# A change to a kernel

A Trainium2 kernel in raw Bass. Each change is traced through the code before it is run; then its result is given, and at the end why.

## The inputs

From the reference program:

~~~python
kernel_name = 'mk_conv_seq_d2_conv_nchw256_258f44'
~~~

The reference program's inputs, by name, type and shape:

~~~text
x: float32 [4, 256, 64, 64]
L0_conv_theta_w: float32 [128, 256]
L0_conv_theta_b: float32 [128]
L0_conv_phi_w: float32 [128, 256]
L0_conv_phi_b: float32 [128]
L0_conv_g_w: float32 [128, 256]
L0_conv_g_b: float32 [128]
L0_conv_w_w: float32 [256, 128]
L0_conv_w_b: float32 [256]
L0_conv_gamma: float32 [256]
L0_conv_beta: float32 [256]
L1_conv_theta_w: float32 [32, 256]
L1_conv_theta_b: float32 [32]
L1_conv_phi_w: float32 [32, 256]
L1_conv_phi_b: float32 [32]
L1_conv_g_w: float32 [128, 256]
L1_conv_g_b: float32 [128]
L1_conv_out_w: float32 [256, 128]
L1_conv_out_b: float32 [256]
L1_conv_gamma: float32 [1]
~~~

## The kernel

This version passes the check below. Parts that the changes do not touch are left out, as marked.

~~~python
from contextlib import ExitStack
import concourse.bass as bass
from concourse import mybir
F32 = mybir.dt.float32
F32R = mybir.dt.float32r
ALU = mybir.AluOpType
ACT = mybir.ActivationFunctionType
AX = mybir.AxisListType
P = 128
B, C, HW = 4, 256, 4096
W_IMG = 64
KT = C // P
CH = 512
NC = HW // CH
NP = B * NC
TL = CH // P
J = HW // 4
JC = J // P
D = C // 8
DV = C // 2
W1 = 2 * D + DV
PCH = CH // 4
NS = NP * TL
LEAD = 11
AHEAD = 2 * TL
LAG = 2
# ... lines 27 to 44 stand in the diff
STAGES = 7
def nonlocal_then_attention(nc, xT_in, x, wpgT, wt, wtT, wwT, ww, ew, woT, bgB, cols, eye, out):
    with ExitStack() as ctx:
        def sb(name, shape, dt=F32):
# ... lines 49 to 66 stand in the diff
        gpool = sb("gpool", [P, GPRING, PCH])
        graw = sb("graw", [P, PCH])
        gT = sb("gT", [P, 2, 2, JC, DV], F32R)
        tp = sb("tp", [2 * D, CH])
# ... lines 71 to 75 left out
        oh = sb("oh", [P, CH], F32R)
        ol = sb("ol", [P, CH], F32R)
        ostage = sb("ostage", [P, KT, CH])
# ... lines 79 to 85 stand in the diff
        nmax = sb("nmax", [P, 2, TL])
        den = sb("den", [P, 2, TL])
        lnden = sb("lnden", [P, TL])
        shift = sb("shift", [P, TL])
        shift_r = sb("shift_r", [P, TL], F32R)
# ... lines 91 to 97 stand in the diff
        scr_w = nc.dram_tensor("scr_w", [2, P, W_SET], F32)
        xin = [sem(f"xin{i}") for i in range(XRING)]
        consts = sem("consts")
        tr_hi = sem("tr_hi")
        tr_lo = sem("tr_lo")
# ... lines 103 to 106 left out
        gram_mm = sem("gram_mm")
# ... lines 108 to 117 left out
        bias_mm = sem("bias_mm")
        bias_ev = sem("bias_ev")
        w_mm = sem("w_mm")
        w_sum = sem("w_sum")
# ... lines 122 to 133 stand in the diff
        phi_pool = sem("phi_pool")
        phi_hi = sem("phi_hi")
# ... lines 136 to 139 left out
        g_mm = sem("g_mm")
        g_raw = sem("g_raw")
        g_bias = sem("g_bias")
        gt_mm = sem("gt_mm")
        gt_hi = sem("gt_hi")
        gt_lo = sem("gt_lo")
        wo_done = sem("wo_done")
# ... lines 147 to 156 left out
        sh_mm = sem("sh_mm")
        sh_ev = sem("sh_ev")
# ... lines 159 to 167 left out
        y_mm = sem("y_mm")
        y_ev = sem("y_ev")
        stored = sem("stored")
        x_v = x.rearrange("b (k p) n -> b p k n", p=P)
        xT_v = xT_in.rearrange("b (c p t) k -> b c p t k", c=NC, p=P)
        out_v = out.rearrange("b (k p) n -> b p k n", p=P)
# ... lines 174 to 180 stand in the diff
        wt_s, wwT_s, wo_s, bgB_s = cst(O_WT, 256), cst(O_WWT, 256), cst(O_WO, 256), cst(O_BGB, P)
        e_s, t1_s, vt_s, evt_s, mrep_s = (kk(mid(o, n)) for o, n in ((O_E, 512), (O_T1, 256), (O_VT, 256), (O_EVT, 256), (O_MREP, 256)))
        gb_s, mn_s, f_s, tsum_s = mid(O_GB, P), mid(O_MN, P), mid(O_F, P), mid(O_TSUM, C)
# ... lines 184 to 189 left out
        def s1_s(b):
            return mid(O_S1 + 512 * (b % 2), 512)
        def hl_s(b):
# ... lines 193 to 207 stand in the diff
            for n in range(NP):
                b, c = divmod(n, NC)
                if n >= XRING:
                    m = n - XRING
                    sp.wait_ge(tr_lo, m + 1)
                    if c in POOL_CHUNKS:
                        sp.wait_ge(acc_done, NC * (m // NC) + c + 1)
# ... lines 215 to 220 stand in the diff
                    sp.wait_ge(xs_lo, p - 1)
                sp.dma_start(xstage[:, p % 2], x_v[b, :, :, c * CH:(c + 1) * CH]).then_inc(xst[p % 2], 16)
            def save_tp(p):
                b, c = divmod(p, NC)
                sp.wait_ge(th_lo, p + 1)
                sp.dma_start(scr_theta[p, 0:D], tph[0:D].bitcast(F32)).then_inc(tp_saved, 16)
                sp.dma_start(scr_theta[p, D:2 * D], tpl[0:D].bitcast(F32)).then_inc(tp_saved, 16)
                sp.wait_ge(phi_lo, p + 1)
                sp.dma_start(scr_phi[b, 0, :, c * PCH:(c + 1) * PCH], phh[D:2 * D].bitcast(F32)).then_inc(tp_saved, 16)
                sp.dma_start(scr_phi[b, 1, :, c * PCH:(c + 1) * PCH], phl[D:2 * D].bitcast(F32)).then_inc(tp_saved, 16)
            def load_theta(m):
                if m >= TH4:
                    sp.wait_ge(e2_mm, TL * (m - TH4 + 1))
                sp.wait_ge(tp_saved, 64 * (m + 1))
                sp.dma_start(theta4[0:2 * D, m % TH4].bitcast(F32), scr_theta[m]).then_inc(th4[m % TH4], 16)
                sp.dma_start(theta4[2 * D:3 * D, m % TH4].bitcast(F32), scr_theta[m, 0:D]).then_inc(th4[m % TH4], 16)
            def load_phi(b):
                sp.wait_ge(tp_saved, 64 * NC * (b + 1))
                if b >= 2:
                    sp.wait_ge(e2_mm, TL * NC * (b - 1))
                for q in range(3):
                    sp.dma_start(phi4[D * q:D * (q + 1), b % 2].bitcast(F32), scr_phi[b, q // 2]).then_inc(ph4, 16)
            def row_shift(m):
                sp.wait_ge(sh_ev, m + 1)
                sp.dma_start(scr_shift[m], shiftT[:]).then_inc(sh_saved, 16)
                sp.wait_ge(sh_saved, 16 * (m + 1))
                sp.dma_start(theta4[3 * D:3 * D + 2, m % TH4].bitcast(F32),
                             scr_shift[m].rearrange("(h r) n -> h (r n)", h=2)).then_inc(sh_row[m % TH4], 16)
            load_x(0)
            load_x(1)
# ... lines 251 to 286 stand in the diff
            nc.gpsimd.memset(smc(S_ONE), 1.0 / HW).then_inc(ones_set, 1)
            pool.wait_ge(ones_set, 1)
            nc.gpsimd.memset(phi4[3 * D:3 * D + 2].bitcast(F32), 1.0).then_inc(one_rows, 1)
            pool.wait_ge(one_rows, 1)
            for n in range(NP):
                b, c = divmod(n, NC)
                if c == 1:
                    pool.wait_ge(xin[(n - 1) % XRING], 16 * ((n - 1) // XRING + 1))
                    pool.wait_ge(xin[n % XRING], 16 * (n // XRING + 1))
                    if b >= 2:
                        pool.wait_ge(tsum, b - 1)
                    nc.gpsimd.tensor_tensor(acc(b), xt_in[:, (n - 1) % XRING], xt_in[:, n % XRING], ALU.add).then_inc(acc_done, 2)
                elif c in POOL_CHUNKS and c > 1:
                    pool.wait_ge(xin[n % XRING], 16 * (n // XRING + 1))
                    pool.wait_ge(acc_done, NC * b + (2 if c == 3 else c if c != 6 else 5))
# ... lines 302 to 313 stand in the diff
                nc.gpsimd.tensor_scalar(tph[0:D], tp[0:D], 1.0, 1.0, ALU.mult, ALU.mult).then_inc(th_hi, 1)
            def theta_lo(p):
                pool.wait_ge(th_hi, p + 1)
                nc.gpsimd.tensor_tensor(tpl[0:D], tp[0:D], tph[0:D], ALU.subtract).then_inc(th_lo, 1)
            def bias_g(p):
                pool.wait_ge(g_raw, p + 1)
                if p >= GPRING:
                    pool.wait_ge(gt_mm, p - GPRING + 1)
                b = p // NC
                nc.gpsimd.tensor_scalar(gpool[:, p % GPRING], graw[:], smc(S_BG + b), 0.0, ALU.add, ALU.add).then_inc(g_bias, 1)
            def probs_hi(s):
                pool.wait_ge(ex2, s + 1)
                if s >= 2:
                    pool.wait_ge(pv_mm, s - 1)
# ... lines 328 to 361 stand in the diff
                    act.wait_ge(mid_ev, STAGES * (b - 2) + 1)
                for m in range(KT):
                    ins = nc.scalar.activation(kk(hl_s(b))[:, m], psum[:, 4 + 2 * (b % 2) + m, 256:512], ACT.Copy, scale=1.0 / HW)
# ... lines 365 to 398 stand in the diff
                if p >= 1:
                    act.wait_ge(th_lo, p)
# ... lines 401 to 412 stand in the diff
                if r == 0 and m >= 2:
                    act.wait_ge(ln_done, m - 1)
                nc.scalar.activation(psum[:, B_E1:B_E1 + 2], psum[:, B_E1:B_E1 + 2], ACT.Exp, bias=nmax[:, m % 2, r:r + 1],
                                     accum_out=den[:, m % 2, r:r + 1]).then_inc(ex1, 1)
                if r == TL - 1:
                    act.wait_ge(ex1, e + 1)
                    if m >= 1:
                        act.wait_ge(sh_all, m)
                    nc.scalar.activation(lnden[:], den[:, m % 2], ACT.Ln).then_inc(ln_done, 1)
            def exponent2(s):
# ... lines 423 to 425 left out
                nc.scalar.activation(expT[:, s % 2], psum[:, B_E2:B_E2 + 2], ACT.Exp).then_inc(ex2, 1)
            def attn_hi(t):
                act.wait_ge(pv_mm, TL * (t + 1))
                if t >= 1:
                    act.wait_ge(y_mm, KT * t)
                nc.scalar.copy(oh[:], psum[:, B_O]).then_inc(o_hi, 1)
            act.wait_ge(variance, 1)
            nc.scalar.activation(smc(S_RT, 2), smc(S_VAR, 2), ACT.Sqrt).then_inc(root, 1)
            nc.scalar.add_instruction(mybir.InstLoadActFuncSet(name=nc.get_next_instruction_name(), act_func_set_id=EXP_LN_SET))
            split_hi(0)
# ... lines 436 to 467 stand in the diff
                nc.tensor.matmul(o, wh, vh, start=start, stop=False)
                nc.tensor.matmul(o, wl, vh, start=False, stop=False)
                return nc.tensor.matmul(o, wh, vl, start=False, stop=stop)
            def gram(n):
                b, c = divmod(n, NC)
                pe.wait_ge(tr_lo, n + 1)
                if c == 0 and b >= 2:
# ... lines 475 to 482 stand in the diff
                o, o2 = psum[:, 2 * (i % 2)], psum[:, 2 * (i % 2) + 1]
                if i == 0:
                    pe.wait_ge(consts, 16 * N_CONST)
# ... lines 486 to 536 left out
            for m in range(KT):
                nc.tensor.transpose(psum[:, B_E1, m * P:(m + 1) * P], sw_s[:, m], ident[:])
# ... lines 539 to 550 stand in the diff
                else:
                    pe.wait_ge(w_sum, b)
# ... lines 553 to 614 stand in the diff
                if r == 0:
                    pe.wait_ge(th4[m % TH4], 32 * (m // TH4 + 1))
                    if m % NC == 0:
                        pe.wait_ge(ph4, 48 * (b + 1))
                if e >= 1:
                    pe.wait_ge(ex1, e)
                else:
                    pe.wait_ge(w_sum, B)
                for h in range(2):
                    ins = nc.tensor.matmul(psum[:, B_E1 + h], theta4[0:3 * D, m % TH4, r * P:(r + 1) * P],
                                           phi4[0:3 * D, b % 2, h * CH:(h + 1) * CH], start=True, stop=True)
                ins.then_inc(e1_mm, 1)
            def energies2(s):
# ... lines 628 to 631 left out
                if s >= 1:
# ... lines 633 to 638 stand in the diff
                ins.then_inc(e2_mm, 1)
            def attend(s):
                t, q = divmod(s, TL)
                b = t // NC
                pe.wait_ge(pt_lo, s + 1)
                if q == 0:
                    if t >= 1:
                        pe.wait_ge(o_lo, t)
                    if t % NC == 0:
                        pe.wait_ge(gt_lo, NC * (b + 1))
                for jj in range(2):
                    ins = split_product(psum[:, B_O], gT[:, b % 2, 0, 2 * q + jj], gT[:, b % 2, 1, 2 * q + jj],
# ... lines 651 to 703 stand in the diff
            steps = [0]
# ... lines 705 to 713 left out
            def pixel_sum(b):
# ... lines 715 to 718 left out
                nc.vector.tensor_reduce(tsum_s, acc(b).rearrange("p t c -> p c t"), AX.X, ALU.add).then_inc(tsum, 1)
            def image_result(b, stage):
# ... lines 721 to 726 stand in the diff
                        ts(mrep_s[:, k], ident[:], 0.0, smc(S_M + 2 * b + k), ALU.mult, ALU.add)
                    ins = tt(mid(O_E, 512), o2, s1_s(b), ALU.add)
# ... lines 729 to 744 left out
                else:
                    for m in range(KT):
                        ins = nc.vector.tensor_tensor_reduce(out=ef[:, O_JUNK + m * P:O_JUNK + (m + 1) * P], in0=o[:, m * P:(m + 1) * P],
# ... lines 748 to 758 stand in the diff
                    gram_sum(b - 1)
# ... lines 760 to 762 left out
                if c == DVE_CHUNKS[1]:
                    m = n - DVE_CHUNKS[1] + DVE_CHUNKS[0]
                    tt(dacc_s, xt_in[:, m % XRING], xt_in[:, n % XRING], ALU.add).then_inc(dacc, 1)
# ... lines 766 to 813 left out
            cp(su_s, psum[:, B_E1, 0:EW]).then_inc(su_ev, 1)
            def weight_sum(b):
                dve.wait_ge(w_mm, b + 1)
                tt(t32(b).rearrange("p (k n) -> p k n", k=KT), psum[:, B_E1:B_E1 + 2, 0:EW], ew_s, ALU.add).then_inc(w_sum, 1)
            def weight_lo(b):
                dve.wait_ge(w_hi, b + 1)
                ta, tb = kk(wmid(b, W_TA, KT * P)), kk(wmid(b, W_TB, KT * P))
# ... lines 821 to 829 stand in the diff
            then(ts(mid(O_GWO, C), wo_s, vc[:, V_G:V_G + 1], None, ALU.mult))
            then(cp(woh[:], mid(O_GWO, C)))
# ... lines 832 to 838 stand in the diff
                    dve.wait_ge(tp_saved, 64 * p)
                nc.vector.tensor_reduce(phip[D:2 * D].rearrange("p (r c) -> p r c", c=W_IMG // 2),
# ... lines 841 to 843 left out
                cp(phh[D:2 * D], phip[D:2 * D]).then_inc(phi_hi, 1)
                dve.wait_ge(phi_hi, p + 1)
                tt(phl[D:2 * D], phip[D:2 * D], phh[D:2 * D], ALU.subtract).then_inc(phi_lo, 1)
            def pool_g(p):
                dve.wait_ge(g_mm, p + 1)
# ... lines 849 to 864 stand in the diff
                if m >= 2 and r == 0:
                    dve.wait_ge(ex1, TL * (m - 1))
                    dve.wait_ge(sh_all, m - 1)
                nc.vector.tensor_reduce(nmax[:, m % 2, r:r + 1], psum[:, B_E1:B_E1 + 2], AX.XY, ALU.max, negate=True).then_inc(mx, 1)
            def make_shift(m):
                dve.wait_ge(ln_done, m + 1)
                tt(shift[:], nmax[:, m % 2], lnden[:], ALU.subtract).then_inc(sh_all, 1)
                dve.wait_ge(sh_all, m + 1)
                cp(shift_r[:], shift[:]).then_inc(sh_hi, 1)
                dve.wait_ge(sh_hi, m + 1)
                if m >= 1:
                    dve.wait_ge(sh_mm, m)
                cp(shift2[:, 0], shift_r[:])
                tt(shift2[:, 1], shift[:], shift_r[:], ALU.subtract).then_inc(sh_two, 1)
            def shift_out(m):
# ... lines 880 to 939 stand in the diff
    from concourse.bass_utils import run_bass_kernel_spmd
# ... lines 941 to 955 left out
        "wpgT": tiles(np.concatenate([a("L0_conv_phi_w"), a("L0_conv_g_w")]).T),
        "wt": a("L0_conv_theta_w"),
        "wtT": tiles(a("L0_conv_theta_w").T),
        "wwT": np.ascontiguousarray(a("L0_conv_w_w").T),
        "ww": tiles(a("L0_conv_w_w")),
        "ew": tiles(np.concatenate([np.eye(C, dtype=f), w1T], 1)),
# ... lines 962 to 975 left out
~~~

## The check

Each version is built for the chip and then run in the instruction-level simulator with its race detector on. The run must end, and the outputs must be finite and agree with the reference within bounds. A version can fail by a data race, a semaphore race, a deadlock, NaN or inf, wrong values, a read of memory that it has not written, or a refusal by the build. The simulator fills memory that was never written with NaN and refuses most reads of bytes that still belong to an earlier tile.

## Change 1, to the kernel above

~~~diff
--- before.py
+++ after.py
@@ -27,18 +27,21 @@
 BN_EPS = 1e-5
 EXP_LN_SET = 6
 XRING = 8
-X1RING = 16
-GPRING = 5
+XTR = 4
+XSR = LEAD + 2
+GPRING = 4
 TH4 = 4
-O_ACC, O_DACC, O_TSUM, O_S1, O_HL = 8192, 10240, 11264, 11520, 12544
-O_E, O_T1, O_GB, O_MN, O_VT, O_EVT, O_F, O_MREP, O_END = \
-    13568, 14080, 14336, 14464, 14592, 14848, 15104, 15232, 15488
-O_T32, O_GWO = 8192, 10240
+O_ACC, O_DACC, O_TSUM, O_S1, O_HL = 12288, 14336, 15360, 15616, 16640
+O_E, O_T1, O_GB, O_MN, O_VT, O_EVT, O_F, O_MREP, O_CST = \
+    17664, 18176, 18432, 18560, 18688, 18944, 19200, 19328, 19584
+O_T32, O_GWO = 12288, 14336
+O_WPG, O_WT, O_WTT, O_WWT, O_WW, O_EW, O_WO, O_BGB, O_END = \
+    [O_CST + o for o in (0, 512, 768, 1024, 1280, 1536, 2432, 2688, 2816)]
 O_V, O_SU, O_SW, O_JUNK = 0, 1040, 1488, 1744
-O_WPG, O_WT, O_WTT, O_WWT, O_WW, O_EW, O_WO, O_BGB, O_CEND = 0, 512, 768, 1024, 1280, 1536, 2432, 2688, 2816
 EW = C + W1
 XG = C + DV
-W_H, W_L, W_TA, W_TB, W_SET = 0, KT * XG, 2 * KT * XG, 2 * KT * XG + KT * P, 2 * KT * XG + 2 * KT * P
+W_XH, W_XL, W_GH, W_GL, W_TA, W_TB, W_SET = 0, KT * C, 2 * KT * C, 2 * KT * C + KT * DV, 2 * KT * XG, 2 * KT * XG + KT * P, 2 * KT * XG + 2 * KT * P
+W_X = W_GH
 S_M, S_TB, S_Q, S_CW, S_WB, S_CB, S_MU, S_DEV, S_VAR, S_S, S_D, S_FB, S_BT, S_BG, S_GB, S_RT, S_AM, S_ONE, S_W = \
     0, 8, 16, 24, 40, 48, 56, 58, 66, 68, 70, 78, 86, 90, 94, 96, 98, 106, 107
 V_BT, V_WB, V_GAM, V_BETA, V_BO, V_BTP, V_BG, V_G, V_BP, V_W = 0, 1, 3, 5, 7, 9, 10, 11, 12, 13
@@ -49,18 +52,18 @@
             return ctx.enter_context(nc.sbuf_tensor(name, shape, dt))
         def sem(name):
             return ctx.enter_context(nc.semaphore(name))
-        with nc.sbuf_tensor("first", [P, X1RING * KT * CH], F32) as first:
+        with nc.sbuf_tensor("first", [P, XSR * 2 * KT * CH], F32) as first:
             pass
-        x1f = sb("x1f", [P, X1RING * KT * CH])
-        x1 = x1f[:, :].rearrange("p (s k n) -> p s k n", s=X1RING, k=KT)
-        xt_in = first[:, :].rearrange("p (s t c) -> p s t c", s=X1RING, t=TL)
+        with nc.sbuf_tensor("first_r", [P, XSR * 2 * KT * CH], F32R) as first_r:
+            pass
+        xs = sb("xs", [P, XSR, 2, KT, CH], F32R)
+        xt_in = first[:, 0:XRING * KT * CH].rearrange("p (s t c) -> p s t c", s=XRING, t=TL)
         xstage = sb("xstage", [P, 2, KT, CH])
-        xsf = sb("xsf", [P, 2 * 2 * KT * CH], F32R)
-        xs = xsf[:, :].rearrange("p (a h k n) -> p a h k n", a=2, h=2, k=KT)
-        xT = xsf[:, :].rearrange("p (a t h c) -> p a t h c", a=2, t=TL, h=2)
         ef = sb("ef", [P, 2 * 2 * CH])
         expT = ef[:, :].rearrange("p (a j n) -> p a j n", a=2, j=2)
         ptf = sb("ptf", [P, 2 * 2 * 2 * CH], F32R)
+        xT_half = [m.rearrange("p (a t h c) -> p a t h c", a=2, t=TL, h=2)
+                   for m in (ptf[:, :], first_r[:, XRING * KT * CH:XRING * KT * CH + 2 * 2 * KT * CH])]
         pT = ptf[:, :].rearrange("p (a h j n) -> p a h j n", a=2, h=2, j=2)
         theta4 = sb("theta4", [P, TH4, CH], F32R)
         phi4 = sb("phi4", [P, 2, J], F32R)
@@ -79,7 +82,6 @@
         wset = sb("wset", [P, 2, W_SET], F32R)
         woh = sb("woh", [P, C], F32R)
         wol = sb("wol", [P, C], F32R)
-        cf = sb("cf", [P, O_CEND])
         ident = sb("ident", [P, P])
         sm = sb("sm", [P, S_W])
         vc = sb("vc", [P, V_W])
@@ -91,7 +93,7 @@
         shift2 = sb("shift2", [P, 2, TL])
         shiftT = sb("shiftT", [2 * TL, P])
         psum = ctx.enter_context(nc.psum_tensor("psum", [P, 8, 512], F32))
-        B_E2, B_E1, B_O, B_X1, B_TG, B_Y = 0, 2, 4, 5, 6, 7
+        B_E2, B_E1, B_O, B_TG, B_Y = 0, 2, 4, 5, 6
         scr_theta = nc.dram_tensor("scr_theta", [NP, 2 * D, CH], F32)
         scr_phi = nc.dram_tensor("scr_phi", [B, 2, D, J], F32)
         scr_shift = nc.dram_tensor("scr_shift", [NP, 2 * TL, P], F32)
@@ -122,12 +124,12 @@
         w_hi = sem("w_hi")
         w_lo = sem("w_lo")
         w_saved = sem("w_saved")
-        w_back = sem("w_back")
+        wx_back = sem("wx_back")
+        wp_back = sem("wp_back")
         xst = [sem(f"xst{i}") for i in range(2)]
         xs_hi = sem("xs_hi")
         xs_lo = sem("xs_lo")
-        x1_mm = sem("x1_mm")
-        x1_ev = sem("x1_ev")
+        xp_mm = sem("xp_mm")
         th_mm = sem("th_mm")
         th_half = sem("th_half")
         th_sum = sem("th_sum")
@@ -174,7 +176,7 @@
         def mid(off, n):
             return first[:, off:off + n]
         def cst(off, n):
-            return cf[:, off:off + n]
+            return first[:, off:off + n]
         def kk(ap):
             return ap.rearrange("p (k n) -> p k n", k=KT)
         wpg_s, wtT_s, ww_s, ew_s = kk(cst(O_WPG, 512)), kk(cst(O_WTT, 256)), kk(cst(O_WW, 256)), kk(cst(O_EW, KT * EW))
@@ -193,15 +195,28 @@
             return mid(O_HL + 512 * (b % 2), 512)
         def t32(b):
             return mid(O_T32 + KT * EW * (b % 2), KT * EW)
+        def xT(n):
+            return xT_half[n % XTR // 2][:, n % 2]
         def smc(off, n=1, parts=P):
             return sm[0:parts, off:off + n]
         def wmid(b, off, n):
             if b < 2:
                 return wset[:, b, off:off + n]
             return ptf[:, (b - 2) * W_SET + off:(b - 2) * W_SET + off + n]
-        N_CONST = 10
+        const_loads = ((ident[:], eye), (vc[:], cols), (cst(O_WPG, 512), wpgT), (cst(O_WTT, 256), wtT), (cst(O_BGB, P), bgB),
+                       (cst(O_WT, 256), wt), (cst(O_WWT, 256), wwT), (cst(O_WW, 256), ww), (cst(O_EW, KT * EW), ew),
+                       (cst(O_WO, 256), woT))
+        N_CONST = len(const_loads)
         POOL_CHUNKS = (0, 1, 3, 4, 6, 7)
         DVE_CHUNKS = (2, 5)
+        def theta_bank(p):
+            return B_TG if p >= LEAD else B_E2 + p % 2
+        def g_bank(p):
+            return B_TG if p >= LEAD else B_Y + p % 2
+        def early(p):
+            first = NC + 1
+            each = AHEAD // (LEAD - first)
+            return range(each * (p - first), each * (p - first + 1)) if p >= first else range(0)
         block = ctx.enter_context(nc.Block())
         @block.sync
         def _(sp):
@@ -215,6 +230,8 @@
                     else:
                         sp.wait_ge(dacc, m // NC + 1)
                 sp.dma_start(xt_in[:, n % XRING], xT_v[b, c]).then_inc(xin[n % XRING], 16)
+                if n >= 2 and n - 2 < N_CONST:
+                    sp.dma_start(*const_loads[n - 2]).then_inc(consts, 16)
             def load_x(p):
                 b, c = divmod(p, NC)
                 if p >= 2:
@@ -251,36 +268,39 @@
             for p in range(LEAD):
                 load_x(p + 2)
                 save_tp(p)
+                if p == NC - 1:
+                    load_phi(0)
+                    for m in range(3):
+                        load_theta(m)
                 if p == 5:
                     sp.wait_ge(w_lo, B)
                     sp.dma_start(scr_w.rearrange("a p n -> p a n"),
                                  ptf[:, 0:2 * W_SET].bitcast(F32).rearrange("p (a n) -> p a n", a=2)).then_inc(w_saved, 16)
-            load_phi(0)
-            for m in range(3):
-                load_theta(m)
             row_shift(0)
             for t in range(NP + 2):
                 p = t + LEAD
+                if t >= 2:
+                    b, c = divmod(t - 2, NC)
+                    sp.wait_ge(y_ev, KT * (t - 1))
+                    sp.dma_start(out_v[b, :, :, c * CH:(c + 1) * CH], ostage[:]).then_inc(stored, 16)
                 if p + 2 < NP:
                     load_x(p + 2)
                 if t + 3 < NP:
                     if (t + 3) % NC == 0:
                         load_phi((t + 3) // NC)
                     load_theta(t + 3)
+                for b in (2, 3):
+                    if t == (0 if b == 2 else NC * (b - 1) - LEAD + 1):
+                        sp.wait_ge(w_saved, 16)
+                        sp.wait_ge(g_mm, NC * (b - 1))
+                        sp.dma_start(wset[:, b % 2, W_X:W_SET].bitcast(F32), scr_w[b - 2, :, W_X:W_SET]).then_inc(wp_back, 16)
+                    if t == NC * (b - 1) + 1:
+                        sp.wait_ge(xp_mm, KT * NC * (b - 1))
+                        sp.dma_start(wset[:, b % 2, 0:W_X].bitcast(F32), scr_w[b - 2, :, 0:W_X]).then_inc(wx_back, 16)
                 if t + 1 < NP:
                     row_shift(t + 1)
                 if p < NP:
                     save_tp(p)
-                for b in (2, 3):
-                    if t == (0 if b == 2 else NC * (b - 1) - LEAD + 1):
-                        sp.wait_ge(w_saved, 16)
-                        sp.wait_ge(g_mm, NC * (b - 1))
-                        sp.wait_ge(x1_mm, KT * NC * (b - 1))
-                        sp.dma_start(wset[:, b % 2].bitcast(F32), scr_w[b - 2]).then_inc(w_back, 16)
-                if 1 <= t <= NP:
-                    b, c = divmod(t - 1, NC)
-                    sp.wait_ge(y_ev, KT * t)
-                    sp.dma_start(out_v[b, :, :, c * CH:(c + 1) * CH], ostage[:]).then_inc(stored, 16)
             sp.wait_ge(stored, 16 * NP)
         @block.gpsimd
         def _(pool):
@@ -302,12 +322,13 @@
                     nc.gpsimd.tensor_tensor(acc(b), acc(b), xt_in[:, n % XRING], ALU.add).then_inc(acc_done, 2 if c - 1 in DVE_CHUNKS else 1)
             def split_hi(p):
                 pool.wait_ge(xst[p % 2], 16 * (p // 2 + 1))
-                pool.wait_ge(g_mm, p - 1)
-                pool.wait_ge(x1_mm, KT * (p - 1))
-                nc.gpsimd.tensor_scalar(xs[:, p % 2, 0], xstage[:, p % 2], 1.0, 1.0, ALU.mult, ALU.mult).then_inc(xs_hi, 1)
+                if p >= XSR:
+                    pool.wait_ge(xp_mm, KT * (p - XSR + 1))
+                nc.gpsimd.tensor_scalar(xs[:, p % XSR, 0], xstage[:, p % 2], 1.0, 1.0, ALU.mult, ALU.mult).then_inc(xs_hi, 1)
             def split_lo(p):
                 pool.wait_ge(xs_hi, p + 1)
-                nc.gpsimd.tensor_tensor(xs[:, p % 2, 1], xstage[:, p % 2], xs[:, p % 2, 0], ALU.subtract).then_inc(xs_lo, 1)
+                pool.wait_ge(xs_lo, p)
+                nc.gpsimd.tensor_tensor(xs[:, p % XSR, 1], xstage[:, p % 2], xs[:, p % XSR, 0], ALU.subtract).then_inc(xs_lo, 1)
             def theta_hi(p):
                 pool.wait_ge(th_sum, p + 1)
                 pool.wait_ge(tp_saved, 64 * p)
@@ -328,34 +349,26 @@
                 if s == 0:
                     pool.wait_ge(w_saved, 16)
                 nc.gpsimd.tensor_scalar(pT[:, s % 2, 0], expT[:, s % 2], 1.0, 1.0, ALU.mult, ALU.mult).then_inc(pt_hi, 1)
-            split_lo(0)
             for p in range(LEAD):
-                if p + 1 < LEAD:
-                    split_lo(p + 1)
-                else:
-                    split_hi(p + 1)
-                    split_lo(p + 1)
                 theta_lo(p)
                 bias_g(p)
+            split_hi(LEAD)
+            split_lo(LEAD)
             for s in range(NS):
                 t, q = divmod(s, TL)
                 p = t + LEAD
                 probs_hi(s)
-                if q == 0 and p + 1 < NP:
+                if q == 0 and 1 <= t and p - 1 < NP:
+                    bias_g(p - 1)
+                if q == 2 and p + 1 < NP:
                     split_hi(p + 1)
-                if q == 1 and p + 1 < NP:
-                    split_lo(p + 1)
-                if q == 2 and p < NP:
+                if q == 3 and p < NP:
                     theta_hi(p)
                     theta_lo(p)
-                if q == 3 and p < NP:
-                    bias_g(p)
+                if q == 3 and p + 1 < NP:
+                    split_lo(p + 1)
         @block.scalar
         def _(act):
-            for dst, src in ((ident[:], eye), (cst(O_WPG, 512), wpgT), (cst(O_WT, 256), wt), (cst(O_WTT, 256), wtT),
-                             (cst(O_WWT, 256), wwT), (cst(O_WW, 256), ww), (cst(O_EW, KT * EW), ew), (cst(O_WO, 256), woT),
-                             (cst(O_BGB, P), bgB), (vc[:], cols)):
-                act.dma_start(dst, src).then_inc(consts, 16)
             def gram_out(b):
                 act.wait_ge(gram_mm, NC * (b + 1))
                 if b >= 2:
@@ -365,34 +378,32 @@
                 ins.then_inc(gram_hl, 1)
             for n in range(NP):
                 act.wait_ge(xin[n % XRING], 16 * (n // XRING + 1))
-                if n >= 2:
-                    act.wait_ge(gram_mm, n - 1)
-                nc.scalar.copy(xT[:, n % 2, :, 0], xt_in[:, n % XRING]).then_inc(tr_hi, 1)
+                if n >= XTR:
+                    act.wait_ge(gram_mm, n - XTR + 1)
+                nc.scalar.copy(xT(n)[:, :, 0], xt_in[:, n % XRING]).then_inc(tr_hi, 1)
                 if n % NC == 0 and n > 0:
                     gram_out(n // NC - 1)
             gram_out(B - 1)
             def split_hi(p):
                 act.wait_ge(xst[p % 2], 16 * (p // 2 + 1))
-                if p >= 2:
-                    act.wait_ge(g_mm, p - 1)
-                    act.wait_ge(x1_mm, KT * (p - 1))
-                else:
+                if p < 2:
                     act.wait_ge(gram_mm, NP)
-                nc.scalar.copy(xs[:, p % 2, 0], xstage[:, p % 2]).then_inc(xs_hi, 1)
+                if p == 6:
+                    act.wait_ge(w_lo, B)
+                    act.wait_ge(wo_done, 1)
+                nc.scalar.copy(xs[:, p % XSR, 0], xstage[:, p % 2]).then_inc(xs_hi, 1)
             def theta_hi(p):
                 act.wait_ge(th_sum, p + 1)
                 if p >= 1:
                     act.wait_ge(tp_saved, 64 * p)
                 nc.scalar.copy(tph[0:D], tp[0:D]).then_inc(th_hi, 1)
-            def x1_out(p, m):
-                b = p // NC
-                act.wait_ge(x1_mm, KT * p + m + 1)
-                if p >= X1RING:
-                    act.wait_ge(y_ev, KT * (p - X1RING) + KT)
-                if p == 8 and m == 0:
-                    act.wait_ge(w_lo, B)
-                nc.scalar.activation(x1[:, p % X1RING, m], psum[:, B_X1], ACT.Identity,
-                                     bias=smc(S_FB + 2 * b + m)).then_inc(x1_ev, 1)
+            def y_out(t, m):
+                b = t // NC
+                act.wait_ge(y_mm, KT * t + m + 1)
+                if m == 0 and t >= 1:
+                    act.wait_ge(stored, 16 * t)
+                nc.scalar.activation(ostage[:, m], psum[:, B_Y + m], ACT.Identity,
+                                     bias=smc(S_FB + 2 * b + m)).then_inc(y_ev, 1)
             def theta_out(p):
                 b = p // NC
                 act.wait_ge(th_mm, p + 1)
@@ -401,12 +412,13 @@
                     act.wait_ge(phi_pool, p)
                 else:
                     act.wait_ge(bias_ev, 1)
-                nc.scalar.activation(tp[:], psum[0:2 * D, B_TG], ACT.Identity,
+                nc.scalar.activation(tp[:], psum[0:2 * D, theta_bank(p)], ACT.Identity,
                                      bias=smc(S_BT + b, 1, 2 * D)).then_inc(th_half, 1)
             def weight_hi(b):
                 act.wait_ge(w_sum, b + 1)
                 nc.scalar.copy(kk(wmid(b, W_TA, KT * P))[:, :, 0:2 * D], kk(t32(b))[:, :, XG:EW])
-                nc.scalar.copy(kk(wmid(b, W_H, KT * XG)), kk(t32(b))[:, :, 0:XG]).then_inc(w_hi, 1)
+                nc.scalar.copy(kk(wmid(b, W_GH, KT * DV)), kk(t32(b))[:, :, C:XG])
+                nc.scalar.copy(kk(wmid(b, W_XH, KT * C)), kk(t32(b))[:, :, 0:C]).then_inc(w_hi, 1)
             def exponent1(e):
                 m, r = divmod(e, TL)
                 act.wait_ge(mx, e + 1)
@@ -436,32 +448,29 @@
             weight_hi(0)
             split_hi(1)
             for p in range(LEAD):
-                x1_out(p, 0)
                 if 1 <= p < B:
                     weight_hi(p)
                 theta_out(p)
                 theta_hi(p)
-                x1_out(p, 1)
                 if p + 2 < LEAD:
                     split_hi(p + 2)
-            for e in range(AHEAD - 1):
-                exponent1(e)
-            for s in range(NS + LAG + 1):
+                for e in early(p):
+                    exponent1(e)
+            for s in range(NS + LAG + 4):
                 t, q = divmod(s, TL)
                 p = t + LEAD
                 if s < NS:
                     exponent2(s)
-                if s + AHEAD - 1 < NS:
-                    exponent1(s + AHEAD - 1)
-                if q == 1 and t >= 1:
+                if q == 1 and 1 <= t <= NP:
                     attn_hi(t - 1)
-                if p < NP:
-                    if q == 0:
-                        x1_out(p, 0)
-                    if q == 1:
-                        theta_out(p)
-                    if q == 3:
-                        x1_out(p, 1)
+                if s + AHEAD < NS:
+                    exponent1(s + AHEAD)
+                if q == 2 and p < NP:
+                    theta_out(p)
+                if q == 3 and 1 <= t <= NP:
+                    y_out(t - 1, 0)
+                if q == 0 and 2 <= t <= NP + 1:
+                    y_out(t - 2, 1)
         @block.tensor
         def _(pe):
             def split_product(o, wh, wl, vh, vl, start, stop):
@@ -475,8 +484,8 @@
                     pe.wait_ge(gram_ev, b - 1)
                 for t in range(TL):
                     for m in range(KT):
-                        ins = nc.tensor.matmul(psum[:, 4 + 2 * (b % 2) + m], xT[:, n % 2, t, 0, m * P:(m + 1) * P],
-                                               xT[:, n % 2, t], start=(c == 0 and t == 0), stop=(c == NC - 1 and t == TL - 1))
+                        ins = nc.tensor.matmul(psum[:, 4 + 2 * (b % 2) + m], xT(n)[:, t, 0, m * P:(m + 1) * P],
+                                               xT(n)[:, t], start=(c == 0 and t == 0), stop=(c == NC - 1 and t == TL - 1))
                 ins.then_inc(gram_mm, 1)
             def image_product(b, stage):
                 i = STAGES * b + stage
@@ -539,12 +548,13 @@
             for m in range(KT):
                 ins = nc.tensor.matmul(psum[:, B_E1, C:EW], sw_s[:, m], ew_s[:, m, C:EW], start=(m == 0), stop=(m == KT - 1))
             ins.then_inc(su_mm, 1)
-            for b in range(B):
+            def bias_product():
+                d_v = smc(S_D, 2 * B).rearrange("p (b m) -> p b m", m=2)
                 for m in range(KT):
-                    nc.tensor.matmul(psum[0:2 * D, B_Y, b:b + 1], ew_s[:, m, XG:EW], smc(S_D + 2 * b + m), start=(m == 0), stop=(m == KT - 1))
+                    nc.tensor.matmul(psum[0:2 * D, B_Y, 0:B], ew_s[:, m, XG:EW], d_v[:, :, m], start=(m == 0), stop=(m == KT - 1))
                 for m in range(KT):
-                    ins = nc.tensor.matmul(psum[:, B_Y, B + b:B + b + 1], ew_s[:, m, C:XG], smc(S_D + 2 * b + m), start=(m == 0), stop=(m == KT - 1))
-            ins.then_inc(bias_mm, 1)
+                    ins = nc.tensor.matmul(psum[:, B_Y, B:2 * B], ew_s[:, m, C:XG], d_v[:, :, m], start=(m == 0), stop=(m == KT - 1))
+                ins.then_inc(bias_mm, 1)
             def weight_product(b):
                 if b == 0:
                     pe.wait_ge(su_ev, 1)
@@ -553,62 +563,53 @@
                 for m in range(KT):
                     ins = nc.tensor.matmul(psum[:, B_E1 + m, 0:EW], v_s(b)[:, m * P:(m + 1) * P], su_s, start=True, stop=True)
                 ins.then_inc(w_mm, 1)
-            def weights(b, part, k, lo, hi):
-                return wset[:, b % 2, part + k * XG + lo:part + k * XG + hi]
-            def ready(p):
+            def project_theta(p, shifts=0):
+                b = p // NC
                 pe.wait_ge(xs_lo, p + 1)
                 if p % NC == 0:
-                    b = p // NC
                     if b < 2:
                         pe.wait_ge(w_lo, b + 1)
                     else:
-                        pe.wait_ge(w_back, 16 * (b - 1))
-            def project_x1(p, m):
-                b = p // NC
-                if m == 0:
-                    ready(p)
-                if KT * p + m >= 1:
-                    pe.wait_ge(x1_ev, KT * p + m)
+                        pe.wait_ge(wp_back, 16 * (b - 1))
+                if p >= LEAD:
+                    pe.wait_ge(sh_ev, shifts)
+                elif p >= 2:
+                    pe.wait_ge(th_sum, p - 1)
+                o, w, x = psum[:, theta_bank(p)], wset[:, b % 2], xs[:, p % XSR]
                 for k in range(KT):
-                    ins = split_product(psum[:, B_X1], weights(b, W_H, k, m * P, (m + 1) * P), weights(b, W_L, k, m * P, (m + 1) * P),
-                                        xs[:, p % 2, 0, k], xs[:, p % 2, 1, k], k == 0, k == KT - 1)
-                ins.then_inc(x1_mm, 1)
-            def project_theta(p):
-                b = p // NC
-                if p >= 1:
-                    pe.wait_ge(g_raw, p)
-                for k in range(KT):
-                    nc.tensor.matmul(psum[:, B_TG], wset[:, b % 2, W_TA + k * P:W_TA + (k + 1) * P],
-                                     xs[:, p % 2, 0, k], start=(k == 0), stop=False)
-                    ins = nc.tensor.matmul(psum[:, B_TG], wset[:, b % 2, W_TB + k * P:W_TB + (k + 1) * P], xs[:, p % 2, 1, k],
-                                           start=False, stop=(k == KT - 1))
+                    nc.tensor.matmul(o, w[:, W_TA + k * P:W_TA + (k + 1) * P], x[:, 0, k], start=(k == 0), stop=False)
+                    ins = nc.tensor.matmul(o, w[:, W_TB + k * P:W_TB + (k + 1) * P], x[:, 1, k], start=False, stop=(k == KT - 1))
                 ins.then_inc(th_mm, 1)
             def project_g(p):
                 b = p // NC
-                pe.wait_ge(th_sum, p + 1)
+                if p >= LEAD:
+                    pe.wait_ge(th_sum, p + 1)
+                elif p >= 2:
+                    pe.wait_ge(g_raw, p - 1)
+                elif p == 0:
+                    pe.wait_ge(bias_ev, 1)
+                o, w, x = psum[:, g_bank(p)], wset[:, b % 2], xs[:, p % XSR]
                 for k in range(KT):
-                    ins = split_product(psum[:, B_TG], weights(b, W_H, k, C, XG), weights(b, W_L, k, C, XG),
-                                        xs[:, p % 2, 0, k], xs[:, p % 2, 1, k], k == 0, k == KT - 1)
+                    ins = split_product(o, w[:, W_GH + k * DV:W_GH + (k + 1) * DV], w[:, W_GL + k * DV:W_GL + (k + 1) * DV],
+                                        x[:, 0, k], x[:, 1, k], k == 0, k == KT - 1)
                 ins.then_inc(g_mm, 1)
-            def turn_g(p, outs, shifts):
+            def turn_g(p, gs, shifts):
                 pe.wait_ge(g_bias, p + 1)
                 if p >= 1:
                     pe.wait_ge(gt_lo, p)
-                else:
-                    pe.wait_ge(bias_ev, 1)
-                if outs > 0:
-                    pe.wait_ge(y_ev, outs)
+                if gs > 0:
+                    pe.wait_ge(g_raw, gs)
                 if shifts > 0:
                     pe.wait_ge(sh_ev, shifts)
-                nc.tensor.transpose(psum[:, B_Y, 0:P], gpool[:, p % GPRING], ident[:]).then_inc(gt_mm, 1)
-            def turned(t):
-                return min(t + NC, NP)
-            def turn_shift(m, outs, gs):
+                nc.tensor.transpose(psum[:, B_TG, 0:P], gpool[:, p % GPRING], ident[:]).then_inc(gt_mm, 1)
+            def turn_shift(m, turned, gs):
                 pe.wait_ge(sh_two, m + 1)
-                pe.wait_ge(gt_lo, gs)
-                if outs > 0:
-                    pe.wait_ge(y_ev, outs)
-                nc.tensor.transpose(psum[0:2 * TL, B_Y, 0:P], shift2[:].rearrange("p h r -> p (h r)"), ident[:]).then_inc(sh_mm, 1)
+                pe.wait_ge(gt_lo, turned)
+                if gs > 0:
+                    pe.wait_ge(g_raw, gs)
+                if m >= 1:
+                    pe.wait_ge(sh_ev, m)
+                nc.tensor.transpose(psum[0:2 * TL, B_TG, 0:P], shift2[:].rearrange("p h r -> p (h r)"), ident[:]).then_inc(sh_mm, 1)
             def energies1(e):
                 m, r = divmod(e, TL)
                 b = m // NC
@@ -633,6 +634,7 @@
                     pe.wait_ge(ex2, s)
                 else:
                     pe.wait_ge(one_rows, 1)
+                    pe.wait_ge(th_sum, LEAD)
                 for jj in range(2):
                     ins = nc.tensor.matmul(psum[:, B_E2 + jj], phi4[0:3 * D + 2, b % 2, (2 * q + jj) * P:(2 * q + jj + 1) * P],
                                            theta4[0:3 * D + 2, t % TH4], start=True, stop=True)
@@ -651,53 +653,63 @@
                                         pT[:, s % 2, 0, jj], pT[:, s % 2, 1, jj],
                                         q == 0 and jj == 0, q == TL - 1 and jj == 1)
                 ins.then_inc(pv_mm, 1)
+            def x1_part(t, m):
+                b = t // NC
+                if t % NC == 0 and m == 0:
+                    if b < 2:
+                        pe.wait_ge(w_lo, b + 1)
+                    else:
+                        pe.wait_ge(wx_back, 16 * (b - 1))
+                if t >= 1:
+                    pe.wait_ge(y_ev, KT * (t - 1) + m + 1)
+                elif m == 0:
+                    pe.wait_ge(g_raw, LEAD)
+                w, x = wset[:, b % 2], xs[:, t % XSR]
+                for k in range(KT):
+                    cols = slice(k * C + m * P, k * C + (m + 1) * P)
+                    ins = split_product(psum[:, B_Y + m], w[:, W_XH:W_XL][:, cols], w[:, W_XL:W_GH][:, cols],
+                                        x[:, 0, k], x[:, 1, k], k == 0, False)
+                ins.then_inc(xp_mm, 1)
             def convolve(t, m):
                 pe.wait_ge(o_lo, t + 1)
-                if KT * t + m >= 1:
-                    pe.wait_ge(y_ev, KT * t + m)
-                pe.wait_ge(gt_lo, turned(t + 1))
-                pe.wait_ge(sh_ev, min(t + 3, NP))
                 if t == 0 and m == 0:
                     pe.wait_ge(wo_done, 1)
-                split_product(psum[:, B_Y], woh[:, m * P:(m + 1) * P], wol[:, m * P:(m + 1) * P], oh[:], ol[:],
-                              True, True).then_inc(y_mm, 1)
+                split_product(psum[:, B_Y + m], woh[:, m * P:(m + 1) * P], wol[:, m * P:(m + 1) * P], oh[:], ol[:],
+                              False, True).then_inc(y_mm, 1)
             weight_product(0)
+            bias_product()
             for p in range(LEAD):
-                project_x1(p, 0)
+                project_theta(p)
                 if 1 <= p < B:
                     weight_product(p)
-                project_theta(p)
-                project_x1(p, 1)
                 project_g(p)
                 if 1 <= p <= NC:
                     turn_g(p - 1, 0, 0)
-            for e in range(AHEAD):
-                energies1(e)
-                if e == TL + 1:
-                    turn_shift(0, 0, NC)
+                for e in early(p):
+                    energies1(e)
+                if p == LEAD - 1:
+                    turn_shift(0, NC, 0)
             for s in range(NS + LAG + 3):
                 t, q = divmod(s, TL)
                 p = t + LEAD
                 if s < NS:
                     energies2(s)
+                if q == 0 and t + NC < NP:
+                    turn_g(t + NC, min(p, NP), t + 1)
+                if q == 1 and t + 1 < NP:
+                    turn_shift(t + 1, min(t + NC + 1, NP), min(p, NP))
+                if q in (0, 1) and 1 <= t <= NP:
+                    x1_part(t - 1, q)
                 if LAG <= s < NS + LAG:
                     attend(s - LAG)
-                if q == 0 and p < NP:
-                    project_x1(p, 0)
-                if q == 1 and t + 1 < NP:
-                    turn_shift(t + 1, KT * max(t - 1, 0), turned(t))
-                if q == 1 and p < NP:
-                    project_theta(p)
+                if q == 2 and p < NP:
+                    project_theta(p, t + 2)
+                if s + AHEAD < NS:
+                    energies1(s + AHEAD)
                 if q in (2, 3) and 1 <= t <= NP:
                     convolve(t - 1, q - 2)
-                if s + AHEAD < NS:
-                    energies1(s + AHEAD)
-                if q == 2 and p < NP:
+                if q == 3 and p < NP:
                     project_g(p)
-                if q == 3 and p < NP:
-                    project_x1(p, 1)
-                if q == 3 and t + NC < NP:
-                    turn_g(t + NC, KT * t, min(t + 2, NP))
         @block.vector
         def _(dve):
             tt, ts, stt, cp = nc.vector.tensor_tensor, nc.vector.tensor_scalar, nc.vector.scalar_tensor_tensor, nc.vector.tensor_copy
@@ -721,6 +733,8 @@
                 i = STAGES * b + stage
                 o, o2 = psum[:, 2 * (i % 2)], psum[:, 2 * (i % 2) + 1]
                 dve.wait_ge(mid_mm, i + 1)
+                if i == 0:
+                    dve.wait_ge(consts, 16 * N_CONST)
                 if stage == 0:
                     then(cp(smc(S_M + 2 * b, 2), o[:, 0:2]))
                     for k in range(KT):
@@ -748,11 +762,10 @@
                                                              in1=ww_s[:, m], scale=1.0, scalar=0.0, op0=ALU.mult, op1=ALU.add,
                                                              accum_out=smc(S_Q + 2 * b + m))
                 ins.then_inc(mid_ev, 1)
-            dve.wait_ge(consts, 16 * N_CONST)
             for n in range(NP):
                 b, c = divmod(n, NC)
                 dve.wait_ge(tr_hi, n + 1)
-                tt(xT[:, n % 2, :, 1], xt_in[:, n % XRING], xT[:, n % 2, :, 0], ALU.subtract).then_inc(tr_lo, 1)
+                tt(xT(n)[:, :, 1], xt_in[:, n % XRING], xT(n)[:, :, 0], ALU.subtract).then_inc(tr_lo, 1)
                 if b >= 1 and c == 0:
                     if b >= 2:
                         image_result(b - 2, STAGES - 1)
@@ -821,9 +834,14 @@
                 ts(tb[:, :, 0:2 * D], kk(ident[:]), 0.0, None, ALU.mult)
                 cp(tb[:, :, 2 * D:4 * D], kk(t32(b))[:, :, XG:EW])
                 tt(ta[:, :, 2 * D:4 * D], kk(t32(b))[:, :, XG:EW], ta[:, :, 0:2 * D], ALU.subtract)
-                tt(kk(wmid(b, W_L, KT * XG)), kk(t32(b))[:, :, 0:XG], kk(wmid(b, W_H, KT * XG)), ALU.subtract).then_inc(w_lo, 1)
+                tt(kk(wmid(b, W_GL, KT * DV)), kk(t32(b))[:, :, C:XG], kk(wmid(b, W_GH, KT * DV)), ALU.subtract)
+                tt(kk(wmid(b, W_XL, KT * C)), kk(t32(b))[:, :, 0:C], kk(wmid(b, W_XH, KT * C)), ALU.subtract).then_inc(w_lo, 1)
+            def split_x(p):
+                dve.wait_ge(xs_hi, p + 1)
+                tt(xs[:, p % XSR, 1], xstage[:, p % 2], xs[:, p % XSR, 0], ALU.subtract).then_inc(xs_lo, 1)
             weight_sum(0)
             weight_lo(0)
+            split_x(0)
             dve.wait_ge(bias_mm, 1)
             ts(smc(S_BT, B, 2 * D), psum[0:2 * D, B_Y, 0:B], vc[0:2 * D, V_BTP:V_BTP + 1], None, ALU.add)
             ts(smc(S_BG, B), psum[:, B_Y, B:2 * B], vc[:, V_BG:V_BG + 1], None, ALU.add).then_inc(bias_ev, 1)
@@ -832,7 +850,7 @@
             tt(wol[:], mid(O_GWO, C), woh[:], ALU.subtract).then_inc(wo_done, 1)
             def theta_sum(p):
                 dve.wait_ge(th_half, p + 1)
-                tt(tp[:], psum[2 * D:4 * D, B_TG], tp[:], ALU.add).then_inc(th_sum, 1)
+                tt(tp[:], psum[2 * D:4 * D, theta_bank(p)], tp[:], ALU.add).then_inc(th_sum, 1)
             def phi_out(p):
                 dve.wait_ge(th_sum, p + 1)
                 if p >= 1:
@@ -849,16 +867,16 @@
                 if p >= 1:
                     dve.wait_ge(g_bias, p)
                 nc.vector.tensor_reduce(graw[:].rearrange("p (r c) -> p r c", c=W_IMG // 2),
-                                        psum[:, B_TG].rearrange("p (r i c j) -> p r c i j", i=2, j=2, c=W_IMG // 2),
+                                        psum[:, g_bank(p)].rearrange("p (r i c j) -> p r c i j", i=2, j=2, c=W_IMG // 2),
                                         AX.XY, ALU.max).then_inc(g_raw, 1)
             def split_g(p):
                 b, c = divmod(p, NC)
                 dve.wait_ge(gt_mm, p + 1)
                 if b >= 2:
                     dve.wait_ge(pv_mm, TL * NC * (b - 1))
-                cp(gT[:, b % 2, 0, c], psum[:, B_Y, 0:P]).then_inc(gt_hi, 1)
+                cp(gT[:, b % 2, 0, c], psum[:, B_TG, 0:P]).then_inc(gt_hi, 1)
                 dve.wait_ge(gt_hi, p + 1)
-                tt(gT[:, b % 2, 1, c], psum[:, B_Y, 0:P], gT[:, b % 2, 0, c], ALU.subtract).then_inc(gt_lo, 1)
+                tt(gT[:, b % 2, 1, c], psum[:, B_TG, 0:P], gT[:, b % 2, 0, c], ALU.subtract).then_inc(gt_lo, 1)
             def row_max(e):
                 m, r = divmod(e, TL)
                 dve.wait_ge(e1_mm, e + 1)
@@ -880,60 +898,50 @@
                 dve.wait_ge(sh_mm, m + 1)
                 if m >= 1:
                     dve.wait_ge(sh_saved, 16 * m)
-                cp(shiftT[:], psum[0:2 * TL, B_Y, 0:P]).then_inc(sh_ev, 1)
+                cp(shiftT[:], psum[0:2 * TL, B_TG, 0:P]).then_inc(sh_ev, 1)
             def probs_lo(s):
                 dve.wait_ge(pt_hi, s + 1)
                 tt(pT[:, s % 2, 1], expT[:, s % 2], pT[:, s % 2, 0], ALU.subtract).then_inc(pt_lo, 1)
             def attn_lo(t):
                 dve.wait_ge(o_hi, t + 1)
                 tt(ol[:], psum[:, B_O], oh[:], ALU.subtract).then_inc(o_lo, 1)
-            def add_x1(t, m):
-                dve.wait_ge(y_mm, KT * t + m + 1)
-                dve.wait_ge(x1_ev, KT * t + m + 1)
-                if m == 0 and t >= 1:
-                    dve.wait_ge(stored, 16 * t)
-                tt(ostage[:, m], psum[:, B_Y], x1[:, t % X1RING, m], ALU.add).then_inc(y_ev, 1)
             for p in range(LEAD):
                 if 1 <= p < B:
                     weight_sum(p)
                 theta_sum(p)
+                if p + 1 < LEAD:
+                    split_x(p + 1)
                 phi_out(p)
                 if 1 <= p < B:
                     weight_lo(p)
                 pool_g(p)
                 if 1 <= p <= NC:
                     split_g(p - 1)
-            for e in range(AHEAD):
-                row_max(e)
-                if e == TL + 1:
+                for e in early(p):
+                    row_max(e)
+                if p == LEAD - 1:
                     make_shift(0)
-                if e == TL + 2:
                     shift_out(0)
             for s in range(NS + LAG + 2):
                 t, q = divmod(s, TL)
                 p = t + LEAD
+                if q == 0 and t + 1 < NP:
+                    make_shift(t + 1)
+                if q == 0 and t + NC < NP:
+                    split_g(t + NC)
                 if 1 <= s <= NS:
                     probs_lo(s - 1)
-                if q == 0 and t >= 1 and t - 1 + NC < NP:
-                    split_g(t - 1 + NC)
                 if q == 1 and t + 1 < NP:
                     shift_out(t + 1)
-                if q == 1 and 1 <= t:
+                if q == 2 and 1 <= t <= NP:
                     attn_lo(t - 1)
-                if q == 2 and p < NP:
-                    theta_sum(p)
-                if q == 2 and 1 <= t:
-                    add_x1(t - 1, 0)
-                if q == 3 and p < NP:
-                    pool_g(p)
                 if s + AHEAD < NS:
                     row_max(s + AHEAD)
                 if q == 2 and p < NP:
+                    theta_sum(p)
+                if q == 3 and p < NP:
                     phi_out(p)
-                if q == 3 and 1 <= t:
-                    add_x1(t - 1, 1)
-                if q == 0 and t + 1 < NP:
-                    make_shift(t + 1)
+                    pool_g(p)
 def kernel(**inputs):
     import numpy as np
     import concourse.bacc as bacc
~~~

### Trace

1. The hunks, in order:
- Constants: XTR=4, XSR=13, GPRING 5→4; `O_*` moved; weight set split into W_XH, W_XL, W_GH, W_GL, W_TA, W_TB.
- Buffers: `x1f`, `xsf`, `cf` go; `xs` has 13 slots over `first`/`first_r`; `xT_half` lies in `ptf` and `first_r`.
- PSUM: B_TG=5, B_Y=6 (banks 6, 7); early theta in banks 0/1, early g in 6/7.
- Semaphores: `wx_back`, `wp_back`, `xp_mm` replace `w_back`, `x1_mm`, `x1_ev`.
- Sync: const loads move here; phi/theta loads move into the lead loop; the store and reload move.
- Pool: splits begin at LEAD; `bias_g(p - 1)`.
- Scalar: `y_out` replaces `x1_out`; early `exponent1`.
- Tensor: `x1_part` opens banks 6/7 and `convolve` closes them; turns move to bank 5.
- Vector: `split_x` added, `add_x1` removed; `split_g` moves one trip earlier and ahead of `probs_lo`.

2. Space. `xs` is 13*2*2*512*4 = 106496 bytes. Removed: 65536 (`x1f`) + 16384 (`xsf`) + 11264 (`cf`) + 512 (`gpool`) = 93696. Growth is 12800. The printed tensors give: xs 106496, xstage 8192, ef 8192, ptf 16384, theta4 8192, phi4 8192, gpool 2048, graw 512, gT 16384, tp 2048, oh/ol 4096, ostage 4096, wset 16384, woh/wol 2048, ident 512, smalls about 1136: 204912 bytes. The five left-out lines 71–75 presumably hold tph, tpl, phip, phh, phl; with tph and tpl at 2048 each and the phi three at 512 each that is 5632, so about 210544 against the about 208 KiB that the Trainium skill's SBUF page gives as usable. It fits on that reckoning, but the left-out lines keep it from being exact.

3. Does the aliasing in `first` let `xs` overwrite live data? An `xs` slot is 2048 words: slots 0–3 cover `xt_in` (0–8191), 4–5 the second xT half (8192–12287), and 6–10 the mid area and constants (12288–22399). `split_hi` 0 and 1 wait `gram_mm` NP and follow `variance`. Slot 6 onwards waits `w_lo` B and `wo_done` 1: T32, GWO, ew and wo have their last readers before those, with `bias_mm` waited by the vector engine ahead of `wo_done`. Closed by `if p == 6:` and its two waits.

4. Constants: the sync queue issues them with n=2..11. Load 11 needs `tr_lo` 4 and a chunk-3 accumulate, neither of which needs an image product. The tensor engine's wait for 160 at i == 0 can therefore be met, and the vector engine now has its own at i == 0. No cycle here.

5. Can `xs_hi` or `xs_lo` be raised by two engines out of order? Pool's `split_hi(11)` follows `theta_lo(10)`, which needs `th_hi` 11, hence `project_theta(10)` and `xs_lo` 11. Both earlier series are complete by then, and `split_lo` adds `pool.wait_ge(xs_lo, p)`. Slot 0 is reused at p=13 after `xp_mm` 2. Ordered.

6. PSUM. Early theta(p) waits `th_sum` p-1 in banks 0/1, and `energies2(0)` waits `th_sum` 11. `project_g(0)` waits `bias_ev` for bank 6, and `x1_part(0,0)` waits `g_raw` 11. Banks 6 and 7 each hold one open group, and `x1_part` waits for `y_out` of the same bank. Bank 5 goes turn_g → (gt_lo) turn_shift → (sh_ev) theta → (th_sum) g → (g_raw) turn_g. No two unordered accesses are found.

7. Lead loop: `early(9)` = 0..3 and `early(10)` = 4..7. `energies1(0)` needs `ph4` and `th4`, issued on sync at p=7, and `w_sum` 4. `exponent1(7)` waits `sh_all` 1, which `make_shift(0)` gives after `row_max(7)`. The lead loop completes.

8. Weight reload: b=2, t=9 waits `xp_mm` 16, which is `x1_part(7,1)` at tensor t=8, q=1. The first use is `x1_part(16,0)`, at t=17. Could the store wait in front of it (y_ev 16) starve it? `y_out(7,1)` runs on scalar at s=36, after `exponent1(44)`, whose `energies1(44)` follows only `x1_part(8,0)`; that needs `w_lo` 2, not the reload. This reload by itself makes no cycle.

9. Does the moved `split_g` still get its wait? It reads `dve.wait_ge(pv_mm, TL * NC * (b - 1))` for b ≥ 2, guarding gT[b % 2]. In the loop it is called as `split_g(t + NC)` at q == 0. For t=0..7 the argument is 8..15, b=1, with no such wait: `split_g(8)` at s=0 needs only `turn_g(8)`, issued at s=0. Those trips run.

10. At t=8, s=32 the argument is 16, so b=2 and the vector queue waits `pv_mm` ≥ 32. `attend(s)` increments once each, so 32 means `attend(31)`. Tensor calls `attend(s - LAG)` with LAG=2, so `attend(31)` is issued at s=33.

11. Tensor at s=32: `energies2(32)`, `turn_g(16, ...)`, `x1_part(7,0)`, `attend(30)` (pt_lo 31, from `probs_lo(30)` at vector s=31), `energies1(40)`. At s=33, q=1: `energies2(33)`, then `turn_shift(9, min(17, 32), 19)`. This waits `pe.wait_ge(gt_lo, 17)`, and the seventeenth `gt_lo` comes only from `split_g(16)`. `attend(31)` stands after it in the same queue. So tensor waits for `split_g(16)`, which waits for `attend(31)`, which is behind the waiting tensor instruction.

12. Could another order free it? `attend(31)` also needs `pt_lo` 32, from `probs_lo(31)`, which the vector queue issues at s=32 after the blocked `split_g(16)`. That is a second cycle, independent of `turn_shift`. Waits sit in each engine's program order, so neither can be bypassed. In the old code `split_g(16)` came at t=9 after `probs_lo`, and `turn_shift` at t=8 asked only for `turned(8)` = 16; both margins are gone.

13. The cycle depends on counts, not timing, so every schedule meets it at s=32/33, a quarter of the way through. Nothing before it appears to race or read unwritten bytes; the tight space total is the only earlier doubt. The forecast is a hang at the third image's first g chunk.

Verdict before the run: it deadlocks (chance of passing: 3 in 100).

### Result

The version deadlocked.

~~~text
DeadlockException: Deadlock detected!
simulate(): machine quiescent with 8 timeline(s) still parked — deadlock:
  Core 0: DVE waits for PE, PE waits for DVE.
  Core 0: DVE is stuck at I-7413 (TensorCopy, kernel.py:877): pv_mm (Sem180) is 31 and must be >= 32. PE I-4347 (Matmult, kernel.py:479) would add 1, but comes 13 instructions after I-4332, where PE is stuck; 96 more instructions would add to it.
  Core 0: PE is stuck at I-4332 (EventSemaphore, just before kernel.py:612): gt_lo (Sem154) is 16 and must be >= 17. DVE I-7415 (TensorTensor, kernel.py:879) would add 1, but comes 1 instruction after I-7413, where DVE is stuck; 15 more instructions would add to it.
  Core 0: ACT is stuck at I-2064 (EventSemaphore, just before kernel.py:427): mx (Sem163) is 40 and must be >= 41. DVE I-7421 (TensorReduce, kernel.py:886) would add 1, but comes 4 instructions after I-7413, where DVE is stuck; 87 more instructions would add to it.
  Core 0: SP is stuck at I-401 (DMACopy, kernel.py:285): y_ev (Sem184) is 13 and must be >= 14. ACT I-2067 (Activation, kernel.py:405) would add 1, but comes 2 instructions after I-2064, where ACT is stuck; 50 more instructions would add to it.
  Core 0: PL is stuck at I-1077 (EventSemaphore, just before kernel.py:351): ex2 (Sem177) is 33 and must be >= 34. ACT I-2070 (Activation, kernel.py:438) would add 1, but comes 4 instructions after I-2064, where ACT is stuck; 94 more instructions would add to it.
~~~

## Trying a fix

Steps 10–12 hold: `pv_mm` 31 of 32 and `gt_lo` 16 of 17 close the cycle. Chunk `c` has its last reader at `attend` 28 + c // 2, so the wait can count that. Separately, `wx_back`'s second load is perhaps unordered against the wait for 16; waiting for the first orders it in any case.

~~~diff
--- before.py
+++ after.py
@@ -297,4 +297,6 @@
                     if t == NC * (b - 1) + 1:
                         sp.wait_ge(xp_mm, KT * NC * (b - 1))
+                        if b > 2:
+                            sp.wait_ge(wx_back, 16 * (b - 2))
                         sp.dma_start(wset[:, b % 2, 0:W_X].bitcast(F32), scr_w[b - 2, :, 0:W_X]).then_inc(wx_back, 16)
                 if t + 1 < NP:
@@ -874,5 +876,5 @@
                 dve.wait_ge(gt_mm, p + 1)
                 if b >= 2:
-                    dve.wait_ge(pv_mm, TL * NC * (b - 1))
+                    dve.wait_ge(pv_mm, TL * (NC * (b - 1) - 1) + c // 2 + 1)
                 cp(gT[:, b % 2, 0, c], psum[:, B_TG, 0:P]).then_inc(gt_hi, 1)
                 dve.wait_ge(gt_hi, p + 1)
~~~

`split_g(16)` now needs `pv_mm` 29, given by `attend(28)` at s=30, and `split_g(24)` needs 61, given at s=62; neither depends on the blocked queue, and each chunk's readers are still covered. The added `wx_back` wait rests on a load issued eight trips earlier. Tail ranges reach the last `attn_lo` and `y_out`. What remains is numerical error or a race in the part not yet run. Chance of passing: 83 in 100.

The patched version passed the check.

The run confirms that the cycle is gone; the patched version was not run on a chip. The patch cures the fault and keeps the early `split_g`, but its count now depends on the order in which `attend` reads chunks. "neither depends on the blocked queue" is false: `attend(28)` needs `probs_lo(28)`, issued earlier there. "unordered" is not borne out by the code: sync issues the second load behind its wait for `y_ev` 32, and `y_out(15,1)` follows `exponent1(76)`, whose `energies1(76)` stands on tensor behind `x1_part(16,0)` and its wait for 16.

## Why change 1 failed

Each queue meets its waits in program order, so neither the awaited increment nor an instruction in front of it in its queue may need the result of the waiter or of an instruction behind the waiter. That rule comes from the code. Before the change `split_g(16)` came at t=9, after `probs_lo`, and `turn_shift(9)` asked only for chunks already split. The Trainium skill's page on hangs names unsatisfiable semaphore waits as a cause, so a chip would hang too (not run).

The trace in hindsight. The forecast was right, and steps 10 and 11 decided it. Step 12's second cycle through `probs_lo(31)` is in the code; the message does not name it, and the patched version removes it too.

Step 8 is false in "follows only `x1_part(8,0)`": at s=36 `energies1(44)` also follows `energies2(36)`, `turn_g(17)` and `attend(34)` on that queue. The conclusion there, that this reload makes no cycle, is not harmed.

Step 2 guessed at the left-out tensors. The result settles that doubt, since the build ran to simulation.

To carry over. When a change moves a call one trip earlier in a software-pipelined loop, recompute the conditional waits inside it at the trip where they first apply, and check that neither the awaited increment nor an instruction in front of it in its queue needs the result of this call or of an instruction behind this call.
